# Splitting the y accumulator hand-over into halves and re-placing the next-segment preparation inside each state

A Trainium2 kernel in raw Bass, reviewed for correctness before it was run.

## The reference

~~~python
import numpy as np
import jax
import jax.numpy as jnp
def _softmax(x, axis=-1):
    return jax.nn.softmax(x, axis=axis)
def _gelu(x):
    return jax.nn.gelu(x, approximate=True)
def _silu(x):
    return jax.nn.silu(x)
def _sigmoid(x):
    return jax.nn.sigmoid(x)
def _layernorm(x, axis=-1, eps=1e-05):
    m = jnp.mean(x, axis=axis, keepdims=True)
    v = jnp.var(x, axis=axis, keepdims=True)
    return (x - m) / jnp.sqrt(v + eps)
def _scatter_add(tgt, idx, src, axis=0):
    return tgt.at[idx].add(src)
def _segment_sum(src, seg, n):
    return jax.ops.segment_sum(src, seg, n)
kernel_name = 'mk_lm_tower_d1_tok_ids256_r4_ffdf00'
def setup_inputs(seed: int=0):
    np.random.seed(seed)
    _w = jnp.asarray
    def _rec_inputs():
        import jax
        import jax.numpy as jnp
        _rk = jax.random.key(seed)
        x = jax.random.randint(jax.random.fold_in(_rk, 1), (2, 2048), 0, 75, jnp.int32)
        mask_BS_i0_1 = jnp.where(jnp.ones((2, 2048), dtype=bool), 0, 1).astype(jnp.int32)
        itok_BS_0_299 = jax.random.randint(jax.random.fold_in(_rk, 22), (2, 2048), 0, 75, jnp.int32)
        return (x, mask_BS_i0_1, itok_BS_0_299)
    x, mask_BS_i0_1, itok_BS_0_299 = _rec_inputs()
    def _L0_tok_setup():
        import jax, jax.numpy as jnp
        import numpy as np
        NUM_SKILLS = 75
        EMB_SIZE = 64
        CURVE_DIM = 64
        B, S = (128, 200)
        def _running_counts(q, r):
            b, s = q.shape
            rows = jnp.arange(b)
            valid = (q >= 0) & (q < NUM_SKILLS)
            idx = jnp.clip(q, 0, NUM_SKILLS - 1)
            def step(carry, xs):
                att, cor = carry
                it, rt, vt = xs
                att = att.at[rows, it].add(vt.astype(jnp.int32))
                cor = cor.at[rows, it].add((rt * vt).astype(jnp.int32))
                return ((att, cor), (att[rows, it], cor[rows, it]))
            init = (jnp.zeros((b, NUM_SKILLS), jnp.int32), jnp.zeros((b, NUM_SKILLS), jnp.int32))
            xs = (idx.T, r.T, valid.T)
            _, (a_t, c_t) = jax.lax.scan(step, init, xs)
            return (a_t.T.astype(jnp.float32), c_t.T.astype(jnp.float32), valid)
        key = jax.random.key(seed)
        ks = jax.random.split(key, 11)
        d3 = CURVE_DIM // 3
        dm = d3 + CURVE_DIM % 3
        return {'q': jax.random.randint(ks[0], (B, S), 0, NUM_SKILLS, dtype=jnp.int32), 'r': jax.random.randint(ks[1], (B, S), 0, 2, dtype=jnp.int32), 'qry': jax.random.randint(ks[2], (B, S), 0, NUM_SKILLS, dtype=jnp.int32), 'skill_w': jax.random.normal(ks[3], (d3,), jnp.float32), 'skill_b': jax.random.normal(ks[4], (d3,), jnp.float32), 'att_w': jax.random.normal(ks[5], (d3,), jnp.float32), 'att_b': jax.random.normal(ks[6], (d3,), jnp.float32), 'mast_w': jax.random.normal(ks[7], (dm,), jnp.float32), 'mast_b': jax.random.normal(ks[8], (dm,), jnp.float32), 'proj_w': jax.random.normal(ks[9], (EMB_SIZE, CURVE_DIM), jnp.float32) * 0.05, 'proj_b': jax.random.normal(ks[10], (EMB_SIZE,), jnp.float32)}
    _L0_tok_all = _L0_tok_setup()
    _L0_tok_in = {k: v for k, v in _L0_tok_all.items() if k in ('skill_w', 'skill_b', 'att_w', 'att_b', 'mast_w', 'mast_b', 'proj_w', 'proj_b')}
    del _L0_tok_all
    def _L0_attn_setup():
        import jax, jax.numpy as jnp
        import numpy as np
        B, S, DIM = (8, 1024, 64)
        DI, K, N, R = (128, 2, 16, 16)
        key = jax.random.key(seed)
        ks = jax.random.split(key, 10)
        s = 0.02
        return {'x': jax.random.normal(ks[0], (B, S, DIM), jnp.float32), 'W_in': jax.random.normal(ks[1], (2 * DI, DIM), jnp.float32) * s, 'conv_w': jax.random.normal(ks[2], (DI, DI), jnp.float32) * s, 'conv_b': jax.random.normal(ks[3], (DI,), jnp.float32) * s, 'x_proj_w': jax.random.normal(ks[4], (K, R + 2 * N, DI), jnp.float32) * s, 'dt_w': jax.random.normal(ks[5], (K, DI, R), jnp.float32) * s, 'dt_b': jax.random.normal(ks[6], (K, DI), jnp.float32) * s, 'A_logs': jax.random.uniform(ks[7], (K * DI, N), jnp.float32), 'Ds': jnp.ones((K * DI,), jnp.float32), 'ln_w': jnp.ones((DI,), jnp.float32), 'ln_b': jnp.zeros((DI,), jnp.float32), 'W_out': jax.random.normal(ks[8], (DIM, DI), jnp.float32) * s}
    _L0_attn_all = _L0_attn_setup()
    _L0_attn_in = {k: v for k, v in _L0_attn_all.items() if k in ('W_in', 'conv_w', 'conv_b', 'x_proj_w', 'dt_w', 'dt_b', 'A_logs', 'Ds', 'ln_w', 'ln_b', 'W_out')}
    del _L0_attn_all
    def _L0_ffn_setup():
        import jax, jax.numpy as jnp
        import numpy as np
        B, T, IN_DIM = (64, 64, 64)
        HID, OUT_DIM = (128, 64)
        N_LAYERS, N_EXPERTS, N_SHARED = (2, 16, 1)
        key = jax.random.key(seed)
        ks = jax.random.split(key, 10)
        s = 0.02
        x = jax.random.normal(ks[0], (B, T, IN_DIM), dtype=jnp.float32)
        route_id = jax.random.randint(ks[1], (B,), 0, N_EXPERTS)
        Wi = jax.random.normal(ks[2], (HID, IN_DIM), dtype=jnp.float32) * s
        bi = jnp.zeros((HID,), dtype=jnp.float32)
        Wr = jax.random.normal(ks[3], (N_LAYERS, N_EXPERTS, HID, HID), dtype=jnp.float32) * s
        br = jax.random.normal(ks[4], (N_LAYERS, N_EXPERTS, HID), dtype=jnp.float32) * s
        Ws = jax.random.normal(ks[5], (N_LAYERS, N_SHARED, HID, HID), dtype=jnp.float32) * s
        bs = jax.random.normal(ks[6], (N_LAYERS, N_SHARED, HID), dtype=jnp.float32) * s
        Wo = jax.random.normal(ks[7], (OUT_DIM, HID), dtype=jnp.float32) * s
        bo = jnp.zeros((OUT_DIM,), dtype=jnp.float32)
        return {'x': x, 'route_id': route_id, 'Wi': Wi, 'bi': bi, 'Wr': Wr, 'br': br, 'Ws': Ws, 'bs': bs, 'Wo': Wo, 'bo': bo}
    _L0_ffn_all = _L0_ffn_setup()
    _L0_ffn_in = {k: v for k, v in _L0_ffn_all.items() if k in ('route_id', 'Wi', 'bi', 'Wr', 'br', 'Ws', 'bs', 'Wo', 'bo')}
    del _L0_ffn_all
    return {'x': x, 'mask_BS_i0_1': mask_BS_i0_1, 'itok_BS_0_299': itok_BS_0_299, 'L0_tok_skill_w': _L0_tok_in['skill_w'], 'L0_tok_skill_b': _L0_tok_in['skill_b'], 'L0_tok_att_w': _L0_tok_in['att_w'], 'L0_tok_att_b': _L0_tok_in['att_b'], 'L0_tok_mast_w': _L0_tok_in['mast_w'], 'L0_tok_mast_b': _L0_tok_in['mast_b'], 'L0_tok_proj_w': _L0_tok_in['proj_w'], 'L0_tok_proj_b': _L0_tok_in['proj_b'], 'L0_attn_W_in': _L0_attn_in['W_in'], 'L0_attn_conv_w': _L0_attn_in['conv_w'], 'L0_attn_conv_b': _L0_attn_in['conv_b'], 'L0_attn_x_proj_w': _L0_attn_in['x_proj_w'], 'L0_attn_dt_w': _L0_attn_in['dt_w'], 'L0_attn_dt_b': _L0_attn_in['dt_b'], 'L0_attn_A_logs': _L0_attn_in['A_logs'], 'L0_attn_Ds': _L0_attn_in['Ds'], 'L0_attn_ln_w': _L0_attn_in['ln_w'], 'L0_attn_ln_b': _L0_attn_in['ln_b'], 'L0_attn_W_out': _L0_attn_in['W_out'], 'L0_ffn_route_id': _L0_ffn_in['route_id'], 'L0_ffn_Wi': _L0_ffn_in['Wi'], 'L0_ffn_bi': _L0_ffn_in['bi'], 'L0_ffn_Wr': _L0_ffn_in['Wr'], 'L0_ffn_br': _L0_ffn_in['br'], 'L0_ffn_Ws': _L0_ffn_in['Ws'], 'L0_ffn_bs': _L0_ffn_in['bs'], 'L0_ffn_Wo': _L0_ffn_in['Wo'], 'L0_ffn_bo': _L0_ffn_in['bo']}
def reference(x, mask_BS_i0_1, itok_BS_0_299, L0_tok_skill_w, L0_tok_skill_b, L0_tok_att_w, L0_tok_att_b, L0_tok_mast_w, L0_tok_mast_b, L0_tok_proj_w, L0_tok_proj_b, L0_attn_W_in, L0_attn_conv_w, L0_attn_conv_b, L0_attn_x_proj_w, L0_attn_dt_w, L0_attn_dt_b, L0_attn_A_logs, L0_attn_Ds, L0_attn_ln_w, L0_attn_ln_b, L0_attn_W_out, L0_ffn_route_id, L0_ffn_Wi, L0_ffn_bi, L0_ffn_Wr, L0_ffn_br, L0_ffn_Ws, L0_ffn_bs, L0_ffn_Wo, L0_ffn_bo):
    import jax
    import jax.numpy as jnp
    def _L0_tok_ref(q, r, qry, skill_w, skill_b, att_w, att_b, mast_w, mast_b, proj_w, proj_b):
        import jax, jax.numpy as jnp
        import numpy as np
        NUM_SKILLS = 75
        EMB_SIZE = 64
        CURVE_DIM = 64
        B, S = (128, 200)
        def _running_counts(q, r):
            b, s = q.shape
            rows = jnp.arange(b)
            valid = (q >= 0) & (q < NUM_SKILLS)
            idx = jnp.clip(q, 0, NUM_SKILLS - 1)
            def step(carry, xs):
                att, cor = carry
                it, rt, vt = xs
                att = att.at[rows, it].add(vt.astype(jnp.int32))
                cor = cor.at[rows, it].add((rt * vt).astype(jnp.int32))
                return ((att, cor), (att[rows, it], cor[rows, it]))
            init = (jnp.zeros((b, NUM_SKILLS), jnp.int32), jnp.zeros((b, NUM_SKILLS), jnp.int32))
            xs = (idx.T, r.T, valid.T)
            _, (a_t, c_t) = jax.lax.scan(step, init, xs)
            return (a_t.T.astype(jnp.float32), c_t.T.astype(jnp.float32), valid)
        attempts, correct, valid = _running_counts(q, r)
        mastery = correct / jnp.maximum(attempts, 1.0)
        skill_f = q.astype(jnp.float32)
        s_enc = skill_f[..., None] * skill_w + skill_b
        n_enc = attempts[..., None] * att_w + att_b
        m_enc = mastery[..., None] * mast_w + mast_b
        tup = jnp.concatenate([s_enc, n_enc, m_enc], axis=-1)
        traj = jnp.einsum('bsc,ec->bse', tup, proj_w) + proj_b
        return jnp.where(valid[..., None], traj, 0.0)
    def _L0_attn_ref(x, W_in, conv_w, conv_b, x_proj_w, dt_w, dt_b, A_logs, Ds, ln_w, ln_b, W_out):
        import jax, jax.numpy as jnp
        import numpy as np
        B, S, DIM = (8, 1024, 64)
        DI, K, N, R = (128, 2, 16, 16)
        Bb, L, dim = x.shape
        K_, DI_, R_ = dt_w.shape
        N_ = A_logs.shape[-1]
        xz = x @ W_in.T
        xx, z = jnp.split(xz, 2, axis=-1)
        z = jax.nn.silu(z)
        xx = jnp.einsum('ed,bld->bel', conv_w, xx) + conv_b[None, :, None]
        xx = jax.nn.silu(xx)
        xs = jnp.stack([xx, jnp.flip(xx, axis=-1)], axis=1)
        x_dbl = jnp.einsum('bkdl,kcd->bkcl', xs, x_proj_w)
        dts, Bs, Cs = jnp.split(x_dbl, [R_, R_ + N_], axis=2)
        dts = jnp.einsum('bkrl,kdr->bkdl', dts, dt_w)
        A = -jnp.exp(A_logs.astype(jnp.float32)).reshape(K_, DI_, N_)
        Dvec = Ds.astype(jnp.float32).reshape(K_, DI_)
        delta = jax.nn.softplus(dts + dt_b[None, :, :, None])
        dT = jnp.moveaxis(delta, -1, 0)
        uT = jnp.moveaxis(xs, -1, 0)
        BsT = jnp.moveaxis(Bs, -1, 0)
        CsT = jnp.moveaxis(Cs, -1, 0)
        def step(h, inp):
            dt, ut, bt, ct = inp
            h = jnp.exp(dt[..., None] * A) * h + (dt * ut)[..., None] * bt[:, :, None, :]
            y = jnp.einsum('bkdn,bkn->bkd', h, ct)
            return (h, y)
        h0 = jnp.zeros((Bb, K_, DI_, N_), jnp.float32)
        _, ysT = jax.lax.scan(step, h0, (dT, uT, BsT, CsT))
        out_y = jnp.moveaxis(ysT, 0, -1) + Dvec[None, :, :, None] * xs
        y = out_y[:, 0] + jnp.flip(out_y[:, 1], axis=-1)
        y = jnp.swapaxes(y, 1, 2)
        mu = y.mean(-1, keepdims=True)
        var = y.var(-1, keepdims=True)
        y = (y - mu) / jnp.sqrt(var + 1e-05) * ln_w + ln_b
        y = y * z
        return y @ W_out.T
    def _L0_ffn_ref(x, route_id, Wi, bi, Wr, br, Ws, bs, Wo, bo):
        import jax, jax.numpy as jnp
        import numpy as np
        B, T, IN_DIM = (64, 64, 64)
        HID, OUT_DIM = (128, 64)
        N_LAYERS, N_EXPERTS, N_SHARED = (2, 16, 1)
        flat = x.reshape(-1, x.shape[-1])
        n_tok = flat.shape[0]
        route = jnp.repeat(route_id, n_tok // route_id.shape[0])
        h = jax.nn.relu(flat @ Wi.T + bi)
        n_layers, n_experts = (Wr.shape[0], Wr.shape[1])
        for l in range(n_layers):
            shared = (jnp.einsum('nd,shd->snh', h, Ws[l]) + bs[l][:, None, :]).mean(axis=0)
            routed = jnp.zeros_like(h)
            for e in range(n_experts):
                ye = h @ Wr[l, e].T + br[l, e]
                routed = routed + jnp.where((route == e)[:, None], ye, 0.0)
            h = jax.nn.relu(shared + routed + h)
        out = h @ Wo.T + bo
        return out.reshape(*x.shape[:-1], out.shape[-1])
    h = _L0_tok_ref(x, mask_BS_i0_1, itok_BS_0_299, L0_tok_skill_w, L0_tok_skill_b, L0_tok_att_w, L0_tok_att_b, L0_tok_mast_w, L0_tok_mast_b, L0_tok_proj_w, L0_tok_proj_b)
    h = h + _L0_attn_ref(_layernorm(h, axis=-1), L0_attn_W_in, L0_attn_conv_w, L0_attn_conv_b, L0_attn_x_proj_w, L0_attn_dt_w, L0_attn_dt_b, L0_attn_A_logs, L0_attn_Ds, L0_attn_ln_w, L0_attn_ln_b, L0_attn_W_out)
    h = h + _L0_ffn_ref(_layernorm(h, axis=-1), L0_ffn_route_id, L0_ffn_Wi, L0_ffn_bi, L0_ffn_Wr, L0_ffn_br, L0_ffn_Ws, L0_ffn_bs, L0_ffn_Wo, L0_ffn_bo)
    return h
_drawn_inputs = setup_inputs
def setup_inputs(seed=0):
    import zlib
    import numpy as np
    out = dict(_drawn_inputs(seed))
    spreads = {'L0_attn_Ds': (1.0, 0.6),
     'L0_attn_ln_w': (1.0, 0.6),
     'L0_attn_ln_b': (0.0, 0.8),
     'L0_ffn_bi': (0.0, 0.8),
     'L0_ffn_bo': (0.0, 0.8)}
    factors = {'L0_tok_skill_b': 3.161,
     'L0_tok_att_b': 3.801,
     'L0_tok_mast_b': 3.344,
     'L0_attn_W_in': 8.0,
     'L0_attn_conv_w': 8.0,
     'L0_attn_conv_b': 8.0,
     'L0_attn_x_proj_w': 8.0,
     'L0_attn_dt_w': 8.0,
     'L0_attn_dt_b': 8.0,
     'L0_attn_A_logs': 8.0,
     'L0_attn_W_out': 8.0,
     'L0_ffn_Wi': 8.0,
     'L0_ffn_Wr': 8.0,
     'L0_ffn_br': 8.0,
     'L0_ffn_Ws': 8.0,
     'L0_ffn_bs': 8.0,
     'L0_ffn_Wo': 8.0}
    for name, (base, spread) in spreads.items():
        noise = np.random.default_rng([zlib.crc32(name.encode()), seed]).standard_normal(out[name].shape)
        drawn = base * np.exp(spread * noise) if base else spread * noise
        out[name] = jnp.asarray(drawn.astype(out[name].dtype))
    for name, factor in factors.items():
        out[name] = (out[name] * factor).astype(out[name].dtype)
    return out
~~~

## The kernel before

This version passed the check below.

Parts that the change does not touch are left out, as marked.

~~~python
from contextlib import ExitStack
import concourse.bass as bass
from concourse import mybir
F32 = mybir.dt.float32
BF16 = mybir.dt.bfloat16
I32 = mybir.dt.int32
U16 = mybir.dt.uint16
ALU = mybir.AluOpType
ACT = mybir.ActivationFunctionType
AX = mybir.AxisListType
ds = bass.ds
B, L = 2, 2048
NSK = 75
E = 64
DI = 128
K = 2
N = 16
R = 16
HID = 128
NX = 16
NL = 2
NR = 64
TG = B * L // NR
T = B * L
NC = T // 128
CB = L // 128
CH = 1024
HC = 512
SL = 256
NSEG = B * K * (L // CH)
UN = 4
IT = N // UN
NF = 4
FR = 3 * 3 * NF
BR = 96
BCR = 112
EPS = 1e-5
BIG = 1e17
Q = T // HC
GQ = HC // TG
CF = {}
# ... lines 42 to 46 left out
CFW = _at
CBF = {"tri": (0, 128), "ind": (128, 128 + CB * CB), "ident": (128 + CB * CB, 256 + CB * CB)}
CBW = 256 + CB * CB
CHN = ["conv_b", "dt_b0", "dt_b1", "d0", "d1", "ln_w", "ln_b", "bi", "bo"]
# ... lines 51 to 53 left out
def bass_lm_tower(nc, tok, consts, constb, cmask, chan, tokm, projt, wint, convt, xbc, xdt, dtw, alog, wout, wit, ws, wo,
                  wr, brb, route, routeb, wsum, out):
    with ExitStack() as ctx:
        def sb(name, shape, dt=F32):
            return ctx.enter_context(nc.sbuf_tensor(name, shape, dt))
        def sem(name):
            return ctx.enter_context(nc.semaphore(name))
        ps = ctx.enter_context(nc.psum_tensor("ps", [128, 8, 512], F32))
# ... lines 62 to 111 left out
        GC = 3 * 128
# ... lines 113 to 173 left out
        GX, GRAM = slice(WDT.stop, WDT.stop + FR), slice(WDT.stop + FR, WDT.stop + FR + NF * NF)
        def con(name, rows=128):
            a, b_ = CF[name]
            return cf[0:rows, a:b_]
# ... lines 178 to 189 left out
        def cbn(name, rows=128):
            a, b_ = CBF[name]
            return cbf[0:rows, a:b_]
        def is_first(it):
            return isinstance(it, int)
        def opt_ge(eng, s, v, ok):
            if ok:
                eng.wait_ge(s, v)
# ... lines 198 to 209 left out
        def prep_du(eng, s, it, width, local, t0):
            eng.wait_ge(x_delta, prepared(s, it) + 1)
            eng.tensor_tensor(du[:, s % 2, ds(local, width)], dl[:, s % 2, ds(local, width)], u[:, ds(t0, width)],
                              ALU.mult).then_inc(x_du, 1)
# ... lines 214 to 246 left out
        def _(pool):
# ... lines 248 to 252 left out
            pool.tensor_tensor(wall, wall, si[:].unsqueeze(1).to_broadcast([HID, NX, NL, HID]), ALU.add
                               ).then_inc(wall_summed, 1)
            pool.tensor_copy(selb[:], con("sel").unsqueeze(2).to_broadcast([128, 2 * N, 128])).then_inc(sel_ready, 1)
            pool.wait_ge(route_step, 5)
            pool.wait_ge(wsum_stored, 32)
            for q in range(2):
                experts(pool, q, q, 1)
            def product(s, it, j):
                st = s * N + it * UN + j
                pool.wait_ge(b_copied, 2 * st + 2)
                pool.tensor_tensor(bv[:, j, :], bv[:, j, :], du[:, s % 2, :], ALU.mult).then_inc(mul_done, 1)
            def turn(s, it):
                nx = s + 1
                if nx < NSEG:
                    nb, nk, nc_ = segment(nx)
                    local = snapped(pool, it * SL if nk == 0 else it * -SL + (IT - 1) * SL)
                for j in range(UN):
                    product(s, it, j)
                    if j == 1 and nx < NSEG:
                        prep_parts(pool, nx, it, SL, 0, local)
                    if j == 2 and nx < NSEG:
                        prep_du(pool, nx, it, SL, local, nb * L + nc_ * CH + local)
            for s in range(NSEG):
                pool.wait_ge(x_du, prepared(s + 1, 0))
                turn(s, 0)
                with pool.Fori(1, IT) as it:
                    turn(s, it)
            with pool.Fori(0, Q // 2 - 1) as qq:
# ... lines 281 to 284 left out
        def _(act):
# ... lines 286 to 289 left out
            act.wait_ge(tot_ready, 1)
            act.activation(tot[:], ps[0:CB, 0, 0:B * NSK], ACT.Copy).then_inc(tot_sb, 1)
            act.wait_ge(tot_ready, 2)
            act.activation(totr[:], ps[0:CB, 0, 256:256 + B * NSK], ACT.Copy).then_inc(tot_sb, 1)
            act.wait_ge(set1, 1)
            act.activation(w2[:], ps[0:E, 7, W2], ACT.Copy).then_inc(set1_sb, 1)
            act.activation(wdt[:], ps[:, 7, WDT].rearrange("p (k d) -> p k d", k=K), ACT.Copy).then_inc(set1_sb, 1)
            act.wait_ge(set2, 1)
            act.activation(gx[:], ps[:, 7, GX], ACT.Copy).then_inc(set2_sb, 1)
            act.activation(gram[:], ps[:, 7, GRAM], ACT.Copy).then_inc(gram_sb, 1)
            act.wait_ge(s_late, 16 * 7)
            act.activation(na[:], al[:], ACT.Exp).then_inc(exp_a, 1)
            act.wait_ge(exp_a, 1)
            act.activation(na[:], na[:], ACT.Copy, scale=-1.0).then_inc(neg_a, 1)
            act.wait_ge(ss_ready, 4)
            act.activation(ss[:, 2, :], ss[:, 1, :], ACT.Ln).then_inc(rstd_ready, 1)
# ... lines 306 to 308 left out
            for c0 in (0, 2):
                act.wait_ge(fts_ready, c0 + 1)
                act.activation(f36[:, 1, c0 * 1024:(c0 + 1) * 1024], ps[0:FR, c0, :].bitcast(BF16), ACT.Copy
                               ).then_inc(fts_act, 1)
            for w, (dst, bias) in enumerate(((u, chn("conv_b")), (z, 0.0))):
# ... lines 314 to 319 left out
            act.preload_act_table_set("natural_log_exp_and_others")
            def prep_exp(s, it, t0, width, bank, bc, o):
                _, k, _ = segment(s)
                act.wait_ge(x_ready, prepared(s, it) + 1)
                act.activation(xe[:, o:o + width], bank[:, :], ACT.Exp, bias=chn(f"dt_b{k}")).then_inc(x_exp, 1)
                act.activation(xh[:, o:o + width], bc, ACT.Identity, scale=con("mbc", BCR)[:, 0:1]).then_inc(x_hi, 1)
            def prep_ln(s, it, width, o):
                act.wait_ge(x_min, prepared(s, it) + 1)
                act.activation(xl[:, o:o + width], xe[:, o:o + width], ACT.Ln, bias=1.0).then_inc(x_ln, 1)
                act.wait_ge(x_rest, prepared(s, it) + 1)
                act.activation(xm[:, o:o + width], xr[:, o:o + width], ACT.Identity, scale=con("mbc", BCR)[:, 1:2]
                               ).then_inc(x_mid, 1)
            for i in range(2):
                prep_exp(0, i, i * HC, HC, ps[:, 1 + 2 * i, :], ps[0:BCR, 2 * i, :], i * HC)
            for i in range(2):
                prep_ln(0, i, HC, i * HC)
            def copy_b(s, n, j, h, bank=7):
                s, n = (s + 1, n - N) if is_first(n) and n >= N else (s, n)
                g = 2 * (s * N + n) + h
                t = phys(segment(s)[1], h) * HC
                act.wait_ge(b_ready, g + 1)
                act.activation(bv[:, j, t:t + HC], ps[:, bank, :], ACT.Copy).then_inc(b_copied, 1)
            def state(s, n, j, ahead):
                _, k, _ = segment(s)
                for h in range(2):
                    g = 2 * (s * N + n) + h
                    t = phys(k, h) * HC
                    opt_ge(act, scan_done, g - 1, not (s == 0 and is_first(n) and n == 0))
                    if ahead:
                        copy_b(s, n + 2, (j + 2) % UN, h)
                    act.activation(ps[:, 2 + h, :], dl[:, s % 2, t:t + HC], ACT.Exp,
                                   scale=na[:, ds(k * N + n, 1)]).then_inc(a_ready, 1)
            def take_y(s):
                b, k, c = segment(s)
                act.wait_ge(sum_done, N * (s + 1))
                act.activation(ysv[:] if s % 4 == 0 else u[:, b * L + c * CH:b * L + (c + 1) * CH],
                               ps[:, 0:2, :].rearrange("p w t -> p (w t)"), ACT.Copy).then_inc(y_taken, 1)
            def turn(s, it):
                for j in range(UN):
                    if j == 0 and s + 1 < NSEG:
                        prep_exp(s + 1, it, None, SL, ps[:, 6, SL:2 * SL], ps[0:BCR, 6, 0:SL], 0)
                    state(s, it * UN + j, j, not (s == NSEG - 1 and is_first(it) and it == IT - 1 and j >= 2))
                    if j == 0 and s + 1 < NSEG:
                        prep_ln(s + 1, it, SL, 0)
                    if is_first(it) and it == 0 and j == 2 and s > 0 and (s - 1) % 4 != 1:
                        take_y(s - 1)
            act.wait_ge(neg_a, 1)
            for g in range(4):
                copy_b(0, g // 2, g // 2, g % 2, 7 - g)
            act.wait_ge(x_delta, 2)
            for s in range(NSEG):
                act.wait_ge(x_delta, prepared(s + 1, 0))
                turn(s, 0)
                with act.Fori(1, IT - 1) as it:
                    turn(s, it)
                turn(s, IT - 1)
            take_y(NSEG - 1)
            def first_part(qq):
                for p in range(2):
                    act.activation(sq[:, p, :], u[:, ds((2 * qq + p) * HC, HC)], ACT.Square).then_inc(q_sq, 1)
                for p in range(2):
                    act.wait_ge(q_var, 2 * qq + p + 1)
                    act.activation(rs[:, p, :], ps[:, 4 * p + 1, :], ACT.Ln, bias=eps[:, 0:1]).then_inc(q_ln, 1)
                for p in range(2):
                    act.wait_ge(q_ln, 2 * qq + p + 1)
                    act.activation(rs[:, p, :], rs[:, p, :], ACT.Exp, scale=-0.5).then_inc(q_rs, 1)
                yield
                for p in range(2):
                    act.wait_ge(q_o, 2 * qq + p + 1)
                    act.activation(sq[E:128, p, :], ps[E:128, 4 * p + 2, :], ACT.Square).then_inc(q_sq2, 1)
                for p in range(2):
                    act.activation(z[0:E, ds((2 * qq + p) * HC, HC)], ps[0:E, 4 * p + 2, :], ACT.Copy
                                   ).then_inc(q_h1, 1)
                yield
                for p in range(2):
# ... lines 395 to 400 left out
                yield
                for p in range(2):
                    act.wait_ge(q_w, 2 * qq + p + 1)
                    act.activation(fa[:, p, :], ps[:, 4 * p, :], ACT.Relu, bias=chn("bi")).then_inc(q_f0, 1)
                yield
            def relu(q, p, ready, dst, done):
                act.wait_ge(ready, q + 1)
                act.activation(dst[:, p, :], ps[:, 4 * p + 3, :], ACT.Relu).then_inc(done, 1)
            def layers(qq, nxt):
                q = 2 * qq
                next(nxt, None)
                for p in range(2):
                    relu(q + p, p, q_l0, fb, q_f1)
                next(nxt, None)
                relu(q, 0, q_l1, fc, q_f2)
                next(nxt, None)
                relu(q + 1, 1, q_l1, fc, q_f2)
                next(nxt, None)
            act.wait_ge(y_taken, 6)
            for _ in first_part(0):
                pass
            with act.Fori(0, Q // 2 - 1) as qq:
                layers(qq, first_part(qq + 1))
            layers(Q // 2 - 1, iter(()))
        @block.vector
        def _(dve):
            dve.memset(eps[:], EPS).then_inc(eps_set, 1)
            dve.wait_ge(s_tok, 16)
            dve.tensor_copy(tf[:], tk[:]).then_inc(tok_f, 1)
            dve.wait_ge(s_iota, 16)
            dve.wait_ge(tok_f, 1)
            iot = con("iota").unsqueeze(1).unsqueeze(1).to_broadcast([128, CB, B, NSK])
            qv = cb_view(tf[:, 0, :]).unsqueeze(3).to_broadcast([128, CB, B, NSK])
            rv = cb_view(tf[:, 1, :]).unsqueeze(3).to_broadcast([128, CB, B, NSK])
            dve.tensor_tensor(oh, iot, qv, ALU.is_equal).then_inc(onehot, 1)
            dve.wait_ge(onehot, 1)
            dve.tensor_tensor(ohq, oh, rv, ALU.mult).then_inc(onehot_r, 1)
# ... lines 438 to 448 left out
            dve.wait_ge(proj_c, 1)
            dve.tensor_scalar(pmean[0:E + 1, 1:2], pmean[0:E + 1, 0:1], -1.0 / E, None, ALU.mult).then_inc(proj_c, 1)
            dve.wait_ge(proj_c, 2)
            dve.tensor_scalar(pt[:, E:2 * E], pt[:, 0:E], pmean[0:E + 1, 1:2], None, ALU.add).then_inc(proj_c, 1)
            dve.wait_ge(cum_used, 6)
            dve.tensor_reduce(cb_view(ft[:, 1, :]), prod[:, 0], AX.X, ALU.add).then_inc(feat, 1)
            dve.tensor_scalar(val[:, 0, :], tf[:, 0, :], 0.0, None, ALU.is_ge).then_inc(feat, 1)
            dve.wait_ge(feat, 2)
            dve.scalar_tensor_tensor(ft[:, 3, :], tf[:, 0, :], float(NSK), val[:, 0, :], ALU.is_lt, ALU.mult
# ... lines 458 to 464 left out
            counts(1, 1)
            dve.tensor_scalar(val[:, 0, :], ft[:, 1, :], 1.0, None, ALU.max).then_inc(feat, 1)
            dve.wait_ge(feat, 5)
            dve.reciprocal(val[:, 1, :], val[:, 0, :]).then_inc(feat, 1)
            counts(1, 2)
            dve.wait_ge(s_con, 16)
            dve.wait_ge(s_si, 16)
            dve.tensor_tensor(si[:], si[:], con("ident").unsqueeze(1).to_broadcast([HID, NL, HID]), ALU.add
                              ).then_inc(si_ready, 1)
            counts(1, 3)
# ... lines 475 to 477 left out
            dve.wait_ge(g_step, 1)
            dve.scalar_tensor_tensor(gwr[:], gwh[:, 0, :], con("m36", FR)[:, 0:1], gp, ALU.mult, ALU.add
                                     ).then_inc(g_step, 1)
            counts(1, 4)
            dve.wait_ge(g_step, 2)
            dve.tensor_copy(gwh[:, 1, :], gwr[:]).then_inc(g_step, 1)
            dve.wait_ge(g_step, 3)
            dve.scalar_tensor_tensor(g36[:], gwh[:, 1, :], con("m36", FR)[:, 1:2], gwr[:], ALU.mult, ALU.add
                                     ).then_inc(g_step, 1)
            counts(1, 5)
# ... lines 488 to 528 left out
            dve.wait_ge(dsum_ready, 1)
            dve.tensor_scalar(dcen[:], con("cen128"), dsum[:, 0:1], None, ALU.mult).then_inc(dcen_ready, 1)
            dve.tensor_reduce(pmean[:, 2:3], wou[:, 0:E], AX.X, ALU.add).then_inc(wou_step, 1)
            dve.wait_ge(wou_step, 1)
            dve.tensor_scalar(pmean[:, 3:4], pmean[:, 2:3], -1.0 / E, None, ALU.mult).then_inc(wou_step, 1)
            dve.wait_ge(wou_step, 2)
            dve.tensor_scalar(wou[:, E:2 * E], wou[:, 0:E], pmean[:, 3:4], None, ALU.add).then_inc(wou_step, 1)
            dve.tensor_copy(brh[:], br[:]).then_inc(bias_step, 1)
            dve.wait_ge(bias_step, 1)
            dve.scalar_tensor_tensor(brr[:], brh[:], con("mbr", BR)[:, 0:1], br[:], ALU.mult, ALU.add
                                     ).then_inc(bias_step, 1)
            dve.wait_ge(bias_step, 2)
            dve.tensor_copy(brh[:], brr[:]).then_inc(bias_step, 1)
            dve.wait_ge(bias_step, 3)
            dve.scalar_tensor_tensor(brp[:], brh[:], con("mbr", BR)[:, 1:2], brr[:], ALU.mult, ALU.add
                                     ).then_inc(bias_step, 1)
            dve.tensor_scalar(ohr[:], rtb[:], con("eid", BR)[:, 0:1], con("eid", BR)[:, 1:2], ALU.is_equal, ALU.max
                              ).then_inc(bias_step, 1)
            dve.tensor_copy(rtw[:, 0, :], rt[:]).then_inc(route_step, 1)
            dve.wait_ge(route_step, 1)
            dve.tensor_scalar(rtw[:, 1, :], rtw[:, 0, :], 0.0, None, ALU.is_ge).then_inc(route_step, 1)
            dve.wait_ge(route_step, 2)
            dve.scalar_tensor_tensor(rtw[:, 2, :], rtw[:, 0, :], float(NX), rtw[:, 1, :], ALU.is_lt, ALU.mult
# ... lines 552 to 555 left out
            dve.wait_ge(route_step, 4)
            dve.tensor_scalar(slot[:], rtw[:, 3, :], float(NX), None, ALU.add).then_inc(route_step, 1)
            def prep_a(s, it, width, bc, o):
                t = prepared(s, it)
                dve.wait_ge(x_exp, t + 1)
                dve.tensor_scalar(xe[:, o:o + width], xe[:, o:o + width], BIG, None, ALU.min).then_inc(x_min, 1)
                dve.wait_ge(x_hi, t + 1)
                dve.tensor_tensor(xr[:, o:o + width], xh[:, o:o + width], bc, ALU.add).then_inc(x_rest, 1)
            def prep_b(s, it, width, bank, o, dst):
                k = segment(s)[1]
                dve.wait_ge(x_ln, prepared(s, it) + 1)
                dve.scalar_tensor_tensor(dst, bank, chn(f"dt_b{k}"), xl[:, o:o + width], ALU.add, ALU.max
                                         ).then_inc(x_delta, 1)
            def plain_parts(c0):
                dve.wait_ge(fts_ready, 4 + c0 + 1)
                dve.tensor_copy(f36[:, 0, c0 * 1024:(c0 + 1) * 1024], ps[0:FR, 7 - c0, :].bitcast(BF16)
                                ).then_inc(fts_dve, 1)
            for i in range(2):
                prep_a(0, i, HC, ps[0:BCR, 2 * i, :], i * HC)
            for i in range(2):
                plain_parts(2 * i)
                plain_parts(2 * i + 1)
                prep_b(0, i, HC, ps[:, 1 + 2 * i, :], i * HC, dl[:, 0, i * HC:(i + 1) * HC])
                prep_parts(dve, 0, i, HC, i * HC, i * HC)
                prep_du(dve, 0, i, HC, i * HC, i * HC)
            def product(s, n, j, h, first):
                st = s * N + n
                g = 2 * st + h
                t = phys(segment(s)[1], h) * HC
                dve.wait_ge(scan_done, g + 1)
                dve.wait_ge(c_ready, g + 1)
                if h == 0:
                    opt_ge(dve, sum_done, st - UN + 1, not first)
                dve.tensor_tensor(pv[:, j, t:t + HC], ps[:, 4 + h, :], hv[:, j % 2, t:t + HC], ALU.mult
                                  ).then_inc(p_done, 1)
            def state(s, n, j):
                b, k, c = segment(s)
                start = s % 2 == 0
                st = s * N + n
                first = s == 0 and is_first(n) and n < UN
                def way(ap):
                    return ap if k == 0 else ap[:, ::-1]
                for h in range(2):
                    g = 2 * st + h
                    t = phys(k, h) * HC
                    if h == 0:
                        opt_ge(dve, p_done, 2 * st - 2, not (s == 0 and is_first(n) and n < 2))
                        dve.wait_ge(mul_done, st + 1)
                        initial = 0.0 if start else carry[:, ds(n, 1)]
                    else:
                        e = phys(k, 0) * HC + (HC - 1 if k == 0 else 0)
                        initial = hv[:, j % 2, e:e + 1]
                        dve.wait_ge(scan_done, g)
                    dve.wait_ge(a_ready, g + 1)
                    dve.tensor_tensor_scan(way(hv[:, j % 2, t:t + HC]), way(ps[:, 2 + h, :]),
                                           way(bv[:, j, t:t + HC]), initial, ALU.mult, ALU.add).then_inc(scan_done, 1)
                    if h == 1:
                        product(s, n, j, 0, first)
                    elif is_first(n) and n == 0:
                        if s > 0:
                            product(s - 1, N - 1, UN - 1, 1, False)
                    else:
                        product(s, n - 1, (j - 1) % UN, 1, first)
                if start:
                    e = CH - 1 if k == 0 else 0
                    dve.wait_ge(scan_done, 2 * st + 2)
                    dve.tensor_copy(carry[:, ds(n, 1)], hv[:, j % 2, e:e + 1]).then_inc(carry_saved, 1)
            def turn(s, it):
                nx = s + 1
                if nx < NSEG:
                    nk = segment(nx)[1]
                    local = snapped(dve, it * SL if nk == 0 else it * -SL + (IT - 1) * SL)
                for j in range(UN):
                    if j == 0 and nx < NSEG:
                        prep_a(nx, it, SL, ps[0:BCR, 6, 0:SL], 0)
                    state(s, it * UN + j, j)
                    if j == 0 and nx < NSEG:
                        prep_b(nx, it, SL, ps[:, 6, SL:2 * SL], 0, dl[:, nx % 2, ds(local, SL)])
            for s in range(NSEG):
                turn(s, 0)
                with dve.Fori(1, IT) as it:
                    turn(s, it)
            product(NSEG - 1, N - 1, UN - 1, 1, False)
            def gated(qq):
                for p in range(2):
                    q = 2 * qq + p
                    dve.wait_ge(q_rs, q + 1)
                    dve.scalar_tensor_tensor(tt[:, p, :], u[:, ds(q * HC, HC)], chn("ln_w"), rs[:, p, :],
                                             ALU.mult, ALU.mult).then_inc(q_t1, 1)
                for p in range(2):
                    q = 2 * qq + p
                    dve.wait_ge(q_t1, q + 1)
                    dve.scalar_tensor_tensor(tt[:, p, :], tt[:, p, :], chn("ln_b"), z[:, ds(q * HC, HC)],
                                             ALU.add, ALU.mult).then_inc(q_t, 1)
# ... lines 650 to 669 left out
        def _(pe):
# ... lines 671 to 675 left out
            def counts(w, g):
                t_in, m_in, data, before = ((cbn("tri"), cm, oh, tot), (con("tri"), cmf, ohq, totr))[w]
                if w == 1:
                    pe.wait_ge(cum_used, g + 1)
                for i in range(3 * g, min(3 * g + 3, CB)):
                    dst = ps[:, 1 + g, (i % 3) * B * NSK:(i % 3 + 1) * B * NSK]
                    pe.matmul(dst, t_in, data[:, i].rearrange("p b s -> p (b s)"), start=True, stop=False)
                    m = pe.matmul(dst, m_in[:, i * 128:(i + 1) * 128], before[:], start=False, stop=True)
                m.then_inc(cum_ready, 1)
            pe.wait_ge(s_cb, 16)
# ... lines 686 to 692 left out
            pe.wait_ge(onehot_r, 1)
            totals(ohq, con("indf"), 256)
            pe.wait_ge(s_w, 16 * 8)
            pe.wait_ge(proj_c, 3)
            pe.matmul(ps[0:E, 7, W2], pt[:, E:2 * E], tm[:], start=True, stop=True)
            for k in range(K):
                at = WDT.start + k * DI
                m = pe.matmul(ps[:, 7, at:at + DI], xd[:, k, :], dw[:, k, :], start=True, stop=True)
            m.then_inc(set1, 1)
            pe.wait_ge(tot_sb, 2)
# ... lines 703 to 706 left out
            pe.wait_ge(pair_ready, 1)
            pe.matmul(ps[:, 7, GX], win[:, 0:DI], w2[:], start=True, stop=True)
            pe.matmul(ps[:, 7, GRAM], con("one64", E), wpair[:].rearrange("p f g -> p (f g)"),
                      start=True, stop=True).then_inc(set2, 1)
            counts(1, 2)
            counts(1, 3)
            pe.wait_ge(set2_sb, 1)
            pe.matmul(ps[0:FR, 0, 0:128], tm[:], pt[:], start=True, stop=True)
            pe.matmul(ps[0:FR, 0, 128:128 + DI], gx[:], cvt[:], start=True, stop=True)
            pe.matmul(ps[0:FR, 0, 128 + DI:128 + 2 * DI], w2[:], win[:, DI:2 * DI], start=True, stop=True
                      ).then_inc(set3, 1)
            counts(1, 4)
            counts(1, 5)
            def parts_t(v, bank):
                for i in range(NC):
                    m = pe.transpose(ps[0:FR, bank(i // 8), :].bitcast(BF16)[:, i % 8 * 128:(i % 8 + 1) * 128],
                                     parts[:, v, i].rearrange("p i j f -> p (i j f)"), cbn("ident"))
                    if i % 8 == 7:
                        m.then_inc(fts_ready, 1)
# ... lines 726 to 728 left out
            pe.wait_ge(gram_sb, 1)
            parts_t(1, lambda i: i)
            for w in range(2):
                wt = g36[:, 128 + w * DI:128 + (w + 1) * DI]
                for i in range(Q):
                    if w == 0 and i % 2 == 0:
                        pe.wait_ge((fts_act, fts_dve)[i // 2 % 2], i // 4 + 1)
                    opt_ge(pe, xz_done, w * Q + i - 3, w * Q + i > 3)
                    pe.matmul(ps[:, 4 + i % 4, :], wt, f36[:, 1, i * HC:(i + 1) * HC], start=True, stop=True
                              ).then_inc(xz_ready, 1)
            def prep(s, u_ap, bc, dt):
                k = segment(s)[1]
                pe.matmul(bc, xb[:, k, :], u_ap, start=True, stop=True)
                pe.matmul(dt, wdt[:, k, :], u_ap, start=True, stop=True).then_inc(x_ready, 1)
            for i in range(2):
                prep(0, u[:, i * HC:(i + 1) * HC], ps[0:BCR, 2 * i, :], ps[:, 1 + 2 * i, :])
            pe.wait_ge(xz_done, 2 * Q)
            parts_t(0, lambda i: 7 - i)
            def spread(s, n, h, bank, which, ready):
                s, n = (s + 1, n - N) if is_first(n) and n >= N else (s, n)
                k = segment(s)[1]
                t = phys(k, h) * HC
                pe.matmul(ps[:, bank, :], selb[0:BCR, ds(which * N + n, 1), :].rearrange("p o d -> p (o d)"),
                          pr[:, s % 2, t:t + HC], start=True, stop=True).then_inc(ready, 1)
            def spread_c(s, n, h):
                g = 2 * (s * N + n) + h
                opt_ge(pe, p_done, g - 1, not (s == 0 and is_first(n) and n == 0))
                spread(s, n, h, 4 + h, 1, c_ready)
            def add_up(s, n, j, w, start, stop=False):
                st = s * N + n
                if w == 0:
                    pe.wait_ge(p_done, 2 * st + 2)
                m = pe.matmul(ps[:, w, :], con("cen128"), pv[:, j, w * HC:(w + 1) * HC], start=start, stop=stop)
                if w == 1:
                    m.then_inc(sum_done, 1)
            def begin_y(s):
                b, k, c = segment(s)
                opt_ge(pe, y_taken, (0, 1, 0, 2)[s % 4] + 3 * (s // 4), s > 0)
                for w in range(2):
                    t = b * L + c * CH + w * HC
                    if k == 0:
                        pe.matmul(ps[:, w, :], dcen[:], u[:, t:t + HC], start=True, stop=False)
                    else:
                        pe.matmul(ps[:, w, :], con("ident"), ysv[:, w * HC:(w + 1) * HC], start=True, stop=False)
            def turn(s, it):
                nx = s + 1
                for j in range(UN):
                    n = it * UN + j
                    if j == 0 and nx < NSEG:
                        nb, nk, nc_ = segment(nx)
                        local = snapped(pe, it * SL if nk == 0 else it * -SL + (IT - 1) * SL)
                        pe.wait_ge(x_delta, prepared(nx, it))
                        if is_first(it) and it == 0 and s == 0:
                            pe.wait_ge(b_copied, 4)
                        prep(nx, u[:, ds(nb * L + nc_ * CH + local, SL)], ps[0:BCR, 6, 0:SL], ps[:, 6, SL:2 * SL])
                    ahead = not (s == NSEG - 1 and is_first(it) and it == IT - 1 and j >= 2)
                    for h in range(2):
                        g = 2 * (s * N + n) + h
                        if ahead:
                            if is_first(n) and n + 2 == N and h == 0:
                                pe.wait_ge(x_parts, prepared(s + 2, 0))
                            pe.wait_ge(b_copied, g + 4)
                            spread(s, n + 2, h, 7, 0, b_ready)
                        if not is_first(it) or it > 0:
                            add_up(s, n - 3, (j + 1) % UN, h, False)
                        elif j == 3:
                            if h == 0 and s % 4 != 2:
                                begin_y(s)
                            add_up(s, 0, 0, h, False)
                        elif s > 0:
                            add_up(s - 1, N - 3 + j, 1 + j, h, False, j == 2 and (s - 1) % 4 != 1)
                        if h == 1:
                            spread_c(s, n, 0)
                        elif not is_first(n) or n > 0:
                            spread_c(s, n - 1, 1)
                        elif s > 0:
                            spread_c(s - 1, N - 1, 1)
            pe.wait_ge(sel_ready, 1)
            pe.wait_ge(x_parts, 2)
            for g in range(4):
                if g % 2 == 0:
                    pe.wait_ge(fts_dve, 4 + g)
                spread(0, g // 2, g % 2, 7 - g, 0, b_ready)
            pe.wait_ge(x_delta, 2)
            pe.wait_ge(dcen_ready, 1)
            for s in range(NSEG):
                turn(s, 0)
                with pe.Fori(1, IT - 1) as it:
                    turn(s, it)
                turn(s, IT - 1)
            spread_c(NSEG - 1, N - 1, 1)
            for j in (1, 2, 3):
                for w in range(2):
                    add_up(NSEG - 1, N - UN + j, j, w, False, j == 3)
            def var(qq):
                for p in range(2):
                    pe.wait_ge(q_sq, 2 * qq + p + 1)
                    pe.matmul(ps[:, 4 * p + 1, :], con("one128"), sq[:, p, :], start=True, stop=True
                              ).then_inc(q_var, 1)
            def attention_out(qq):
                for p in range(2):
                    q = 2 * qq + p
                    pe.wait_ge(q_t, q + 1)
                    pe.matmul(ps[:, 4 * p + 2, :], wou[:], tt[:, p, :], start=True, stop=False)
                    pe.matmul(ps[:, 4 * p + 2, :], g36[:, 0:128], f36[:, 0, ds(q * HC, HC)], start=False, stop=True
                              ).then_inc(q_o, 1)
            def var2(qq):
                for p in range(2):
                    pe.wait_ge(q_sq2, 2 * qq + p + 1)
                    pe.matmul(ps[:, 4 * p + 1, :], con("one64")[E:128, :], sq[E:128, p, :], start=True, stop=True
                              ).then_inc(q_var2, 1)
            def ffn_in(qq):
                for p in range(2):
                    pe.wait_ge(q_hn, 2 * qq + p + 1)
                    pe.matmul(ps[:, 4 * p, :], wi_[E:128, :], hn[E:128, p, :], start=True, stop=True).then_inc(q_w, 1)
            def layer(l, qq, p):
                q = 2 * qq + p
                src, ready, done = ((fa, q_f0, q_l0), (fb, q_f1, q_l1))[l]
                bank = 4 * p + 3
                if l == 0:
                    if not isinstance(qq, int) or qq > 0:
                        pe.wait_ge(q_out, q - 1)
                    for half in range(2):
                        pe.wait_ge(we_loaded[p][half], 16 * (GQ // 2) * (qq + 1))
                pe.wait_ge(ready, q + 1)
                pe.matmul(ps[:, bank, :].rearrange("p (g t) -> p g t", t=TG), brp[:, l * HID:(l + 1) * HID],
                          ohr[:, ds(q * GQ, GQ)].unsqueeze(2).to_broadcast([BR, GQ, TG]), start=True, stop=False)
                for g in range(GQ):
                    m = pe.matmul(ps[:, bank, g * TG:(g + 1) * TG], we[:, p * GQ + g, l, :],
                                  src[:, p, g * TG:(g + 1) * TG], start=False, stop=(g == GQ - 1))
                m.then_inc(done, 1)
            def ffn_out(qq):
                for p in range(2):
                    pe.wait_ge(q_f2, 2 * qq + p + 1)
                    pe.matmul(ps[:, 4 * p + 3, :], wo_[:], fc[:, p, :], start=True, stop=True).then_inc(q_wo, 1)
            def both(qq):
                var(qq + 1)
# ... lines 866 to 886 left out
def constants():
# ... lines 888 to 892 left out
    eye = np.eye(128, dtype=np.float32)
    put("ident", eye)
    put("tri", (i[:, None] <= i[None, :]).astype(np.float32))
    put("cen128", eye - np.float32(1 / DI))
    put("one128", np.full((128, 128), 1 / DI, np.float32))
    put("one64", np.full((128, 128), 1 / E, np.float32))
    put("iota", np.tile(np.arange(NSK, dtype=np.float32), (128, 1)))
# ... lines 900 to 908 left out
    put("indf", np.tile(np.eye(CB, dtype=np.float32).reshape(1, -1), (128, 1)))
# ... lines 910 to 919 left out
def kernel(**inputs):
# ... lines 921 to 945 left out
    arrays = {
# ... lines 947 to 950 left out
        "tokm": np.tile(m, (1, FR // NF)),
# ... lines 952 to 956 left out
        "wr": f["Wr"].transpose(1, 3, 0, 2), "brb": np.tile(np.pad(bb, ((0, 31 - NX), (0, 0))), (3, 1)), "route": route, "routeb": np.tile(route, (BR, 1)),
# ... lines 958 to 960 left out
    args = [nc.dram_tensor(n, v.shape, mybir.dt.from_np(v.dtype), kind="ExternalInput").ap()
            for n, v in arrays.items()]
    args.append(nc.dram_tensor("wsum", (NX + 1, HID, NL, HID), F32, kind="Internal").ap())
    args.append(nc.dram_tensor("h_t", (E, T), F32, kind="ExternalOutput").ap())
# ... lines 965 to 968 left out
~~~

## The change

The scan phase should stall less where one segment hands over to the next. The y accumulator in PSUM banks 0 and 1 is now begun, summed and taken one 512-column half at a time, so `sum_done` and `y_taken` count halves. The first segment's accumulator is begun before the loop. ACT's `prep_exp` and DVE's `prep_a` move from before a state to between its two halves, so the scan's own operands go first.

~~~diff
--- before.py
+++ after.py
@@ -338,9 +338,9 @@
                 g = 2 * (s * N + n) + h
                 t = phys(segment(s)[1], h) * HC
                 act.wait_ge(b_ready, g + 1)
                 act.activation(bv[:, j, t:t + HC], ps[:, bank, :], ACT.Copy).then_inc(b_copied, 1)
-            def state(s, n, j, ahead):
+            def state(s, n, j, ahead, after):
                 _, k, _ = segment(s)
                 for h in range(2):
                     g = 2 * (s * N + n) + h
                     t = phys(k, h) * HC
@@ -348,22 +348,27 @@
                     if ahead:
                         copy_b(s, n + 2, (j + 2) % UN, h)
                     act.activation(ps[:, 2 + h, :], dl[:, s % 2, t:t + HC], ACT.Exp,
                                    scale=na[:, ds(k * N + n, 1)]).then_inc(a_ready, 1)
-            def take_y(s):
+                    after(h)
+            def take_y(s, w):
                 b, k, c = segment(s)
-                act.wait_ge(sum_done, N * (s + 1))
-                act.activation(ysv[:] if s % 4 == 0 else u[:, b * L + c * CH:b * L + (c + 1) * CH],
-                               ps[:, 0:2, :].rearrange("p w t -> p (w t)"), ACT.Copy).then_inc(y_taken, 1)
+                t = b * L + c * CH + w * HC
+                act.wait_ge(sum_done, 2 * N * (s + 1) - 1 + w)
+                act.activation(ysv[:, w * HC:(w + 1) * HC] if s % 4 == 0 else u[:, t:t + HC], ps[:, w, :], ACT.Copy
+                               ).then_inc(y_taken, 1)
             def turn(s, it):
+                def after(j, h):
+                    if j == 0 and s + 1 < NSEG:
+                        if h == 0:
+                            prep_exp(s + 1, it, None, SL, ps[:, 6, SL:2 * SL], ps[0:BCR, 6, 0:SL], 0)
+                        else:
+                            prep_ln(s + 1, it, SL, 0)
+                    if is_first(it) and it == 0 and j == 2 and s > 0 and (s - 1) % 4 != 1:
+                        take_y(s - 1, h)
                 for j in range(UN):
-                    if j == 0 and s + 1 < NSEG:
-                        prep_exp(s + 1, it, None, SL, ps[:, 6, SL:2 * SL], ps[0:BCR, 6, 0:SL], 0)
-                    state(s, it * UN + j, j, not (s == NSEG - 1 and is_first(it) and it == IT - 1 and j >= 2))
-                    if j == 0 and s + 1 < NSEG:
-                        prep_ln(s + 1, it, SL, 0)
-                    if is_first(it) and it == 0 and j == 2 and s > 0 and (s - 1) % 4 != 1:
-                        take_y(s - 1)
+                    state(s, it * UN + j, j, not (s == NSEG - 1 and is_first(it) and it == IT - 1 and j >= 2),
+                          lambda h: after(j, h))
             act.wait_ge(neg_a, 1)
             for g in range(4):
                 copy_b(0, g // 2, g // 2, g % 2, 7 - g)
             act.wait_ge(x_delta, 2)
@@ -372,9 +377,10 @@
                 turn(s, 0)
                 with act.Fori(1, IT - 1) as it:
                     turn(s, it)
                 turn(s, IT - 1)
-            take_y(NSEG - 1)
+            for w in range(2):
+                take_y(NSEG - 1, w)
             def first_part(qq):
                 for p in range(2):
                     act.activation(sq[:, p, :], u[:, ds((2 * qq + p) * HC, HC)], ACT.Square).then_inc(q_sq, 1)
                 for p in range(2):
@@ -415,9 +421,9 @@
                 relu(q, 0, q_l1, fc, q_f2)
                 next(nxt, None)
                 relu(q + 1, 1, q_l1, fc, q_f2)
                 next(nxt, None)
-            act.wait_ge(y_taken, 6)
+            act.wait_ge(y_taken, 12)
             for _ in first_part(0):
                 pass
             with act.Fori(0, Q // 2 - 1) as qq:
                 layers(qq, first_part(qq + 1))
@@ -584,12 +590,12 @@
                 t = phys(segment(s)[1], h) * HC
                 dve.wait_ge(scan_done, g + 1)
                 dve.wait_ge(c_ready, g + 1)
                 if h == 0:
-                    opt_ge(dve, sum_done, st - UN + 1, not first)
+                    opt_ge(dve, sum_done, 2 * (st - UN) + 2, not first)
                 dve.tensor_tensor(pv[:, j, t:t + HC], ps[:, 4 + h, :], hv[:, j % 2, t:t + HC], ALU.mult
                                   ).then_inc(p_done, 1)
-            def state(s, n, j):
+            def state(s, n, j, middle):
                 b, k, c = segment(s)
                 start = s % 2 == 0
                 st = s * N + n
                 first = s == 0 and is_first(n) and n < UN
@@ -615,8 +621,10 @@
                         if s > 0:
                             product(s - 1, N - 1, UN - 1, 1, False)
                     else:
                         product(s, n - 1, (j - 1) % UN, 1, first)
+                    if h == 0:
+                        middle()
                 if start:
                     e = CH - 1 if k == 0 else 0
                     dve.wait_ge(scan_done, 2 * st + 2)
                     dve.tensor_copy(carry[:, ds(n, 1)], hv[:, j % 2, e:e + 1]).then_inc(carry_saved, 1)
@@ -625,11 +633,12 @@
                 if nx < NSEG:
                     nk = segment(nx)[1]
                     local = snapped(dve, it * SL if nk == 0 else it * -SL + (IT - 1) * SL)
                 for j in range(UN):
-                    if j == 0 and nx < NSEG:
-                        prep_a(nx, it, SL, ps[0:BCR, 6, 0:SL], 0)
-                    state(s, it * UN + j, j)
+                    def middle():
+                        if j == 0 and nx < NSEG:
+                            prep_a(nx, it, SL, ps[0:BCR, 6, 0:SL], 0)
+                    state(s, it * UN + j, j, middle)
                     if j == 0 and nx < NSEG:
                         prep_b(nx, it, SL, ps[:, 6, SL:2 * SL], 0, dl[:, nx % 2, ds(local, SL)])
             for s in range(NSEG):
                 turn(s, 0)
@@ -753,24 +762,22 @@
             def spread_c(s, n, h):
                 g = 2 * (s * N + n) + h
                 opt_ge(pe, p_done, g - 1, not (s == 0 and is_first(n) and n == 0))
                 spread(s, n, h, 4 + h, 1, c_ready)
-            def add_up(s, n, j, w, start, stop=False):
+            def add_up(s, n, j, w, stop=False):
                 st = s * N + n
                 if w == 0:
                     pe.wait_ge(p_done, 2 * st + 2)
-                m = pe.matmul(ps[:, w, :], con("cen128"), pv[:, j, w * HC:(w + 1) * HC], start=start, stop=stop)
-                if w == 1:
-                    m.then_inc(sum_done, 1)
-            def begin_y(s):
+                pe.matmul(ps[:, w, :], con("cen128"), pv[:, j, w * HC:(w + 1) * HC], start=False, stop=stop
+                          ).then_inc(sum_done, 1)
+            def begin_y(s, w):
                 b, k, c = segment(s)
-                opt_ge(pe, y_taken, (0, 1, 0, 2)[s % 4] + 3 * (s // 4), s > 0)
-                for w in range(2):
-                    t = b * L + c * CH + w * HC
-                    if k == 0:
-                        pe.matmul(ps[:, w, :], dcen[:], u[:, t:t + HC], start=True, stop=False)
-                    else:
-                        pe.matmul(ps[:, w, :], con("ident"), ysv[:, w * HC:(w + 1) * HC], start=True, stop=False)
+                t = b * L + c * CH + w * HC
+                opt_ge(pe, y_taken, 2 * ((0, 1, 0, 2)[s % 4] + 3 * (s // 4)) - 1 + w, s > 0)
+                if k == 0:
+                    pe.matmul(ps[:, w, :], dcen[:], u[:, t:t + HC], start=True, stop=False)
+                else:
+                    pe.matmul(ps[:, w, :], con("ident"), ysv[:, w * HC:(w + 1) * HC], start=True, stop=False)
             def turn(s, it):
                 nx = s + 1
                 for j in range(UN):
                     n = it * UN + j
@@ -789,38 +796,41 @@
                                 pe.wait_ge(x_parts, prepared(s + 2, 0))
                             pe.wait_ge(b_copied, g + 4)
                             spread(s, n + 2, h, 7, 0, b_ready)
                         if not is_first(it) or it > 0:
-                            add_up(s, n - 3, (j + 1) % UN, h, False)
+                            add_up(s, n - 3, (j + 1) % UN, h)
                         elif j == 3:
-                            if h == 0 and s % 4 != 2:
-                                begin_y(s)
-                            add_up(s, 0, 0, h, False)
+                            if s > 0 and s % 4 != 2:
+                                begin_y(s, h)
+                            add_up(s, 0, 0, h)
                         elif s > 0:
-                            add_up(s - 1, N - 3 + j, 1 + j, h, False, j == 2 and (s - 1) % 4 != 1)
+                            add_up(s - 1, N - 3 + j, 1 + j, h, j == 2 and (s - 1) % 4 != 1)
                         if h == 1:
                             spread_c(s, n, 0)
                         elif not is_first(n) or n > 0:
                             spread_c(s, n - 1, 1)
                         elif s > 0:
                             spread_c(s - 1, N - 1, 1)
+            pe.wait_ge(x_delta, 1)
+            pe.wait_ge(dcen_ready, 1)
+            for w in range(2):
+                begin_y(0, w)
             pe.wait_ge(sel_ready, 1)
             pe.wait_ge(x_parts, 2)
             for g in range(4):
                 if g % 2 == 0:
                     pe.wait_ge(fts_dve, 4 + g)
                 spread(0, g // 2, g % 2, 7 - g, 0, b_ready)
             pe.wait_ge(x_delta, 2)
-            pe.wait_ge(dcen_ready, 1)
             for s in range(NSEG):
                 turn(s, 0)
                 with pe.Fori(1, IT - 1) as it:
                     turn(s, it)
                 turn(s, IT - 1)
             spread_c(NSEG - 1, N - 1, 1)
             for j in (1, 2, 3):
                 for w in range(2):
-                    add_up(NSEG - 1, N - UN + j, j, w, False, j == 3)
+                    add_up(NSEG - 1, N - UN + j, j, w, j == 3)
             def var(qq):
                 for p in range(2):
                     pe.wait_ge(q_sq, 2 * qq + p + 1)
                     pe.matmul(ps[:, 4 * p + 1, :], con("one128"), sq[:, p, :], start=True, stop=True
~~~

## The check

The check is the build for the chip, then a run in the instruction-level simulator with its race detector on. The run must end, and the outputs must be finite and agree with the reference within bounds. The ways it can end:

A. it passes
B. a data race: two accesses to the same memory (SBUF, PSUM or DRAM) that nothing orders, a PSUM bank conflict among them
C. a semaphore race: a wait that different increments can meet, or an increment or clear that is not ordered with a wait and can change what the wait sees
D. deadlock or hang: instructions wait on each other for ever, whether the build finds the cycle, the simulator stops, or the run times out
E. NaN or inf turns up in an output or on the way
F. wrong values: finite, but they differ from the reference by more than the check allows
G. a read of memory that was never written or still holds another tile's data, or an access out of bounds
H. the build refuses the kernel: no space, an operand or instruction that the hardware rules do not allow, or a check of the builder such as low-precision accumulation
I. the chip stops the program with an error

## The review, before the run

**sum_done.** Only PE increments it, now once per `add_up`. States run in order with w = 0 then 1, so state st, half w leaves it at 2·st + w + 1.
- `take_y` waits `2 * N * (s + 1) - 1 + w`. The last state is N(s+1)−1, whose halves leave 2N(s+1)−1 and 2N(s+1). Exact.
- DVE's `product` waits `2 * (st - UN) + 2`, which means both halves of state st−4 have been summed. That matches reuse of `pv[:, j]`, and the unguarded h = 1 write is covered too.
- The final count is 256, the same as `scan_done` and `p_done`.

**y_taken.** Only ACT increments it. Takes happen for s = 0, 2, 3, 4, 6, 7, two each, so 12 matches `act.wait_ge(y_taken, 12)`. `begin_y` waits 1+w for s=1, 3+w for s=3, 5+w for s=4, 7+w for s=5 and 9+w for s=7. Each is the same-half take of segment s−1. s = 2 and 6 neither begin nor follow a take, so the accumulation continues.

**Banks 0 and 1 at the hand-over.** ACT reads bank 0 while PE may write bank 1, which are different banks. PE's next write to bank w is `begin_y(s, w)`, behind the matching take. The Trainium skill's PSUM page says a starting matmul clears written-bits only in its own bank, so starting bank 1 after summing into bank 0 is harmless.

**Early `begin_y(0, w)`: least trusted.** Banks 0 and 1 last held `prep(0, …)` for i = 0.
- Their readers are ACT's `xe` and `xh`, then DVE's `xr` and `prep_b`.
- `pe.wait_ge(x_delta, 1)` is met by `prep_b(0, 0)`. It follows `prep_a(0, 0)` in DVE order, and that waited for `x_exp` and `x_hi`. All four reads are therefore done, given that DVE finishes in order.
- The i = 1 preparation uses banks 2 and 3, `parts_t(0)` and the first spreads use 4 to 7, so nothing touches 0 and 1 until `add_up`.
- `u` is complete because PE passed `xz_done` at 2·Q. `dcen` has its own wait.
- No cycle: `prep_b(0, 0)` needs `fts_ready` 6, and PE issues all of `parts_t(0)` before this wait.

**u and ysv.** `take_y(2)` and `take_y(3)` write chunks whose preparation and `begin_y` reads lie earlier on PE. The pool's `prep_du` reads precede `mul_done`, the scan, `p_done` and `sum_done`. `begin_y(3)` reads `ysv` at `y_taken` ≥ 3, after both halves of take 0. `take_y(4)` overwrites it only after sums that follow that read.

**Deadlock at j = 0.**
- ACT now runs Exp h0, `prep_exp`, Exp h1, `prep_ln`. DVE runs scan h0, the previous product, `prep_a`, scan h1, `prep_b`.
- `prep_exp` needs `x_ready`, which PE issues at the start of j = 0 after the earlier `x_delta`.
- The previous product needs `c_ready`, from PE's h = 0 pass. PE's h = 0 pass needs `copy_b` of state n+1 and older products only.
- `prep_ln` still follows Exp h1, and `prep_a` does not wait on anything later. No cycle.

**Deadlock at j = 2.** After Exp h0 ACT waits for `add_up(s-1, N-1, 3, 0)`. PE reaches it after `b_copied` ≥ 2(sN+4), met by ACT's j = 1 half 1, and `p_done` ≥ 2sN, met in DVE's state(s, 0). Neither needs ACT's j = 2 half 1. The second take is alike.

**Scratch buffers.** `xe`, `xh` and `xr` are written later than before, and `xl`, `xm` in the same place. The previous pool read of them precedes `mul_done` of j = 2. Bank 6 is read by ACT first, then by DVE behind `x_hi` and `x_ln`, and rewritten behind `x_delta`.

**Python.** `lambda h: after(j, h)` and `middle` are called within the same j, so late binding does no harm. All `add_up` calls fit the shortened signature. `begin_y(0, …)` computes −1 and 0 but skips the wait.

**Numerics.** The same matmuls run in the same order per bank, and the copies only split by columns.

The remaining risk is an unshown wait on either rescaled semaphore.

A 0.90, B 0.04, C 0.01, D 0.02, E 0.003, F 0.015, G 0.004, H 0.006, I 0.002

Forecast: A

## The result

The version passed the check.

## Why

The run ended with outputs within bounds and no race reported. No earlier try or run with a part left out is shown, so the reasons below come from the code, and every broken variant named is not run.

**sum_done now counts halves.** `add_up` increments once per call, w = 0 then w = 1, so state st and half w bring it to 2·st + w + 1. `act.wait_ge(sum_done, 2 * N * (s + 1) - 1 + w)` is exactly the last state of segment s for that half. For s = 0 the values are 31 and 32. The old `N * (s + 1)` would have asked segment 0 for 16, met halfway through the sum, so this wait would no longer have held ACT until the last state was added. On DVE, `2 * (st - UN) + 2` means both halves of state st − 4 are summed before its `pv[:, j]` slot is rewritten. Keeping `st - UN + 1` would have been met before that sum, so this wait would no longer have covered PE's read; the order would then rest on the `c_ready` wait, whose matmul PE issues after that `add_up`.

**y_taken also counts halves.** Segments 0, 2, 3, 4, 6 and 7 are taken, two halves each, giving 12. `begin_y` waits 1+w, 3+w, 5+w, 7+w and 9+w for s = 1, 3, 4, 5 and 7. Each is the same half of the segment before. With the old value, segment 4 would have asked for 3, met by the first half of segment 2's take, so `y_taken` would no longer have held PE until ACT had read the bank; the order would then rest on the `b_copied` wait and ACT's program order.

**The early begin of segment 0.** Banks 0 and 1 last held the first preparation, `prep(0, ...)` with i = 0. ACT reads them for `xe` and `xh`. DVE reads them for `xr` in `prep_a` and again in `prep_b`. `pe.wait_ge(x_delta, 1)` is met by that `prep_b`, which follows `prep_a` in DVE order, and `prep_a` waited for `x_exp` and `x_hi`. Without the wait, PE could overwrite the banks under those reads. Until the first `add_up` nothing else uses them: the spreads go to 4 to 7, ACT's Exp to 2 and 3, the next preparation to 6.

**The take between two halves of ACT's state.** In code order on ACT, `copy_b` and Exp of half 0 at j = 2 come first, then `take_y(s - 1, 0)`, then half 1. On PE at j = 2, half 0, `pe.wait_ge(b_copied, g + 4)` stands before `add_up(s-1, N-1, 3, 0)`. That wait is for 2sN + 8, reached by ACT's copies at j = 1. The second half needs 2sN + 9, reached by the copy of j = 2, half 0, before the first take. So this wait closes no cycle; the `p_done` wait of 2sN in `add_up` is met in DVE's first state of the segment. With the take at j = 1, half 0, ACT would wait for that same sum, while PE waited for the copy in j = 1, half 1, which stands later on ACT: a deadlock.

**prep_exp and prep_a in the middle.** ACT's `prep_exp` waits for `x_ready`, which PE issues at the start of j = 0. DVE's `prep_a` waits for `prep_exp`, which needs nothing from DVE's second scan. DVE's second scan needs Exp of half 1, which ACT issues after `prep_exp` and which waits only for the previous state's scans and a spread.

**Not settled.** Some lines of the waiting engines are left out; the pass shows only that no wait there did harm. Nothing shown says whether the change made the kernel faster.

## On a chip

The simulator pass leaves open whether the bank 0 and 1 hand-over holds under real engine timing. The Trainium skill's PSUM page says that two engines on one bank and quadrant at once raise an error on the chip, and the early `begin_y(0, w)` relies on DVE finishing the `prep_a` read before the `prep_b` that raises `x_delta`. No chip run is shown.

## The review in hindsight

The forecast was right. The deciding step was turning both rescaled semaphores into formulas and matching every shown wait: 2·st + w + 1 for `sum_done`, and the list 1+w, 3+w, 5+w, 7+w, 9+w with a total of 12 for `y_taken`.

The second deciding step was at j = 2, where the review named the exact `b_copied` value that PE needs before the sum ACT waits for, and found that it is met before ACT stops. For the second half it says only "The second take is alike". The value differs there (2sN + 9, met by the copy at j = 2, half 0), but the conclusion holds.

Its least trusted place, the early `begin_y(0, w)`, was worked out down to the four reads of banks 0 and 1, with the reliance on DVE order stated openly. The closing reservation about an unshown wait was fair, since lines are left out.

## What to carry to other kernels

When a semaphore's unit changes, for example from whole tiles to halves, write its value after each increment as a formula and check every wait against it, the final total included. When a wait is moved between two halves of a stage, list what the other engine must pass before its answer, check that each of those signals that the waiter itself raises stands earlier in its own code, and trace the rest through the engines that raise them. When a PSUM bank is started earlier than before, name every reader of its previous contents and, for each, the wait that covers it and any engine order that wait relies on.
